# A change to a kernel

A Trainium2 kernel in raw Bass. Each change is traced through the code before it is run; then its result is given, and at the end why.

## The inputs

From the reference program:

~~~python
kernel_name = 'mk_gnn_preln_d2_gnn_r8_1e8d78'
~~~

The reference program's inputs, by name, type and shape:

~~~text
x: float32 [3750, 256]
src: int32 [120000]
dst: int32 [120000]
edge_type_8: int32 [120000]
L0_gnn_conv_weights: float32 [8, 4, 256, 64]
L0_gnn_attn_l: float32 [8, 4, 64]
L0_gnn_attn_r: float32 [8, 4, 64]
L0_gnn_h_bias: float32 [256]
L1_gnn_basis: float32 [4, 256, 256]
L1_gnn_comp: float32 [8, 4]
L1_gnn_loop_w: float32 [256, 256]
L1_gnn_h_bias: float32 [256]
L1_gnn_ln_gamma: float32 [256]
L1_gnn_ln_beta: float32 [256]
~~~

## The kernel

This version passes the check below. Parts that the changes do not touch are left out, as marked.

~~~python
from contextlib import ExitStack
import concourse.bass as bass
import numpy as np
from concourse import mybir
N, E, D, NREL, NH, HD = 3750, 120000, 256, 8, 4, 64
NB = 30
TAIL = N - (NB - 1) * 128
PAIRS = (E + NB * 255) // 256
CH = 2 * PAIRS
G = 32
GROUPS = [(k, min(G, CH - k)) for k in range(0, CH, G)]
KT = -(-CH // 128)
ER, EC = 125, 960
EP = E + 128
ROW0 = D + NH
FAR = 1048576.0
NEG = -1e30
CUT = 1e31
BIG = float(2.0**100)
F32, I32, BF16, FR = mybir.dt.float32, mybir.dt.int32, mybir.dt.bfloat16, mybir.dt.float32r
UPPER = -4096
ALU = mybir.AluOpType
ACT = mybir.ActivationFunctionType
AX = mybir.AxisListType.X
VE, TE = mybir.EngineType.DVE, mybir.EngineType.PE
class Queue:
    def __init__(self, sem, lag=0):
        self.items, self.sem, self.n, self.lag = [], sem, 0, lag
    def __call__(self, fn, *waits):
        if self.lag and self.n >= self.lag:
            waits = (*waits, (self.sem, self.n + 1 - self.lag))
        self.n += 1
        self.items.append((fn, waits, (self.sem, 1)))
        return (self.sem, self.n)
    def quiet(self, fn, *waits):
        self.items.append((fn, waits, None))
    def dma(self, stream, fn, *waits):
        stream[1] += 16
        self.items.append((fn, waits, (stream[0], 16)))
        return (stream[0], stream[1])
    def last(self):
        return (self.sem, self.n)
    def play(self, eng):
        seen = {}
        for fn, waits, inc in self.items:
            for w in waits:
                if w is not None and seen.get(w[0].num, 0) < w[1]:
                    eng.wait_ge(w[0], w[1])
                    seen[w[0].num] = w[1]
            ins = fn(eng)
            if inc is not None:
                ins.then_inc(inc[0], inc[1])
def program(nc, x, src, dst, et, w0, al, ar, hb0, basis, comp, loopw, hb1, gam, bet, out):
    tab0 = nc.dram_tensor("tab0", [NB * 128 * NREL, ROW0], F32).ap()
    tab1 = nc.dram_tensor("tab1", [NB * 128 * NREL, D], F32).ap()
    w1d = nc.dram_tensor("w1d", [128, 18 * 256], F32).ap()
    sdst = nc.dram_tensor("sdst", [EP, 1], F32).ap()
    skey = nc.dram_tensor("skey", [EP, 1], F32).ap()
    okey = nc.dram_tensor("okey", [E], F32).ap()
    place = nc.dram_tensor("place", [N, 1], F32).ap()
    dlt = nc.dram_tensor("dlt", [KT * 128, 128], BF16).ap()
    rtot = nc.dram_tensor("rtot", [ER], F32).ap()
    ctx = ExitStack()
    with ctx:
        def sb(name, shape, dt=F32):
            return ctx.enter_context(nc.sbuf_tensor(name, shape, dt))
        def sem(name):
            return ctx.enter_context(nc.semaphore(name))
        def stream(name):
            return [sem(name), 0]
        def over(name, shape, dt, at):
            return nc.alloc_sbuf_tensor_at(name, shape, dt, offset=at)[tuple(slice(None) for _ in shape)]
        X = sb("X", [128, NB, D])
        acc_at = nc.sbuf_base
        ACC = sb("ACC", [128, NB * ROW0])
        z_at = nc.sbuf_base
        Z = sb("Z", [128, 2 * G * ROW0])
        FE = Z[:, :].rearrange("p (s k f) -> p s k f", s=2, f=ROW0)
        ST = Z[:, 0:2 * NREL * ROW0].rearrange("p (s r f) -> p s r f", s=2, f=ROW0)
        z0 = 2 * NREL * ROW0
        W0 = Z[:, z0:z0 + 4096].rearrange("p (c n) -> p c n", c=2)
        BAS = Z[:, z0 + 4096:z0 + 6144].rearrange("p (c b o) -> p c b o", c=2, b=4)
        PRD = Z[:, z0 + 6144:z0 + 8192]
        ALR = Z[:, z0 + 8192:z0 + 12288].rearrange("p (a n) -> p a n", a=2)
        OHZ = sb("OHZ", [128, 2 * G * 128])
        OH = OHZ[:, :].rearrange("p (s k d) -> p s k d", s=2, d=128)
        W1 = OHZ[:, 0:4608].rearrange("p (c n) -> p c n", c=2)
        DLB = OHZ[:, G * 128:].bitcast(BF16).rearrange("p (s k e) -> p s k e", s=2, e=128)
        DN, SN, TN, KN, JN = (OHZ[0:ER, EC * i:EC * (i + 1)] for i in range(5))
        TK = OHZ[:, 4800:5824].rearrange("p (t e) -> p t e", e=128)
        TL = OHZ[:, 5824:6848].rearrange("p (t e) -> p t e", e=128)
        H = OHZ[:, 6848:7360].rearrange("p (s f) -> p s f", s=2)
        HT = OHZ[:, 7360:7872].rearrange("p (s f) -> p s f", s=2)
        ER3 = sb("ER3", [128, 3, NB * 32], BF16)
        idb = sb("idb", [128, 128], BF16)
        DL = sb("DL", [128, KT * 128], BF16)
        KI = sb("KI", [128, KT * 128], I32)
        TD = sb("TD", [128, KT, 128])
        iob = sb("iob", [128, 128])
        ident = sb("ident", [128, 128])
        sel = sb("sel", [128, 4, 128])
# ... lines 102 to 104 left out
        rows = sb("rows", [128, 4, D])
        cmp_ = sb("cmp", [128, 32])
        wel = sb("wel", [128, 2, 64])
        weh = sb("weh", [128, 2, 64], FR)
        wex = sb("wex", [128, 2, 64], FR)
        WH = (over("wh0", [128, 2, 2048], FR, acc_at), over("wh1", [128, 2, 2304], FR, z_at + 4 * z0))
        WX = (over("wx0", [128, 2, 2048], FR, z_at + 4 * z0 + 32768), over("wx1", [128, 2, 2304], FR, z_at + 4 * z0 + 18432))
        HX = (over("hx0", [128, 2, 2, 256], FR, acc_at + 16384), over("hx1", [128, 2, 2, 256], FR, z_at + 4 * z0 + 36864))
        HM = [t[:, a:a + 512].rearrange("p (s f) -> p s f", s=2) for t, a in ((ACC, 5120), (OHZ, 5632))]
        MT = (ACC[:, 5632:7680], OHZ[:, 4608:5632])
# ... lines 115 to 143 left out
        TH = sb("TH", [128, G, NREL])
        ERM = sb("ERM", [128, G, 32])
        TLB = ERM[:, 0:16, :].rearrange("p k r -> p (k r)").bitcast(BF16).rearrange("p (t e) -> p t e", e=128)
        ERS = sb("ERS", [128, G * 4])
        EV = sb("EV", [128, G * 4])
        E2 = sb("E2", [128, G * 4])
        DTS = sb("DTS", [128, 128])
        QQ = sb("QQ", [128, 129])
        FW = sb("FW", [128, 128])
        BW = sb("BW", [128, 128])
        MX = sb("MX", [128, 128])
        ZR = sb("ZR", [128, 128])
        EX = sb("EX", [128, 128])
        PK = sb("PK", [128, 4])
        RV = sb("RV", [1, 4, 128])
        cont = sb("cont", [1, 128])
        sing = sb("sing", [1, 128])
        MK = sb("MK", [1, 4, 128])
        sf = sb("sf", [1, 128])
        tb = sb("tb", [1, 128])
        CF = sb("CF", [1, 2, 128])
        CC = sb("CC", [128, 2])
# ... lines 166 to 170 left out
        nxt = sb("nxt", [ER, 1])
        vio = sb("vio", [1, 1])
        flag = sb("flag", [1, 1], I32)
        qi = TH[0:ER, :, :].rearrange("p k r -> p (k r)").bitcast(I32).rearrange("p (a q) -> p a q", a=2)
        qf_ = ERM[0:ER, 0:16, :].rearrange("p k r -> p (k r)").rearrange("p (a q) -> p a q", a=4)
        qc = sb("qc", [ER, 8])
        qn = sb("qn", [ER, 2], I32)
        qs = FW[0:ER, 0:60].rearrange("p (a n) -> p a n", a=2)
        PB = [ctx.enter_context(nc.psum_tensor(f"PB{i}", [128, 512], F32)) for i in range(8)]
        V, S, P = (Queue(sem(f"s_{n}"), lag=2) for n in ("dve", "act", "pool"))
        T, Y = (Queue(sem(f"s_{n}")) for n in ("pe", "sp"))
        d_e, d_w, d_m = (stream(f"d_{n}") for n in ("edges", "weights", "misc"))
        d_x = [stream(f"d_x{i}") for i in range(4)]
        d_key, d_dst, d_off, d_w1 = (stream(f"d_{n}") for n in ("key", "dst", "off", "w1"))
        d_dlt = stream("d_dlt")
        d_dlb = [stream("d_dlb0"), stream("d_dlb1")]
        d_tab = [stream("d_tab0"), stream("d_tab1")]
        d_fe = [stream("d_fe0"), stream("d_fe1")]
        d_out = stream("d_out")
        def v(fn, *w):
            return V(fn, V.last(), *w)
        zx = V(lambda e: e.memset(X[:, NB - 1, :], 0.0))
        zn = V(lambda e: e.memset(nxi[:, :], 1 << 20))
        full = (NB - 1) * 128
        got_x = {}
        def load_x(i, a, b):
            t = Y.dma(d_x[i], lambda e: e.dma_start(X[:, a:b, :], x[a * 128:b * 128, :].rearrange("(b p) f -> p b f", p=128)))
            got_x.update({k: t for k in range(a, b)})
        load_x(0, 0, 6)
        Y.dma(d_e, lambda e: e.dma_start(DN.bitcast(I32), dst.rearrange("(p c) -> p c", c=EC)))
        Y.dma(d_e, lambda e: e.dma_start(SN.bitcast(I32), src.rearrange("(p c) -> p c", c=EC)))
        Y.dma(d_e, lambda e: e.dma_start(nxi[0:ER - 1, :], dst[EC:E].rearrange("(p c) -> p c", c=EC)[:, 0:1]), zn)
        got_e = Y.dma(d_e, lambda e: e.dma_start(TN.bitcast(I32), et.rearrange("(p c) -> p c", c=EC)))
        load_x(1, 6, 14)
        load_x(2, 14, NB - 1)
        got_x[NB - 1] = Y.dma(d_x[3], lambda e: e.dma_start(X[0:TAIL, NB - 1, :], x[full:N, :]), zx)
        wv = w0.rearrange("r h (c p) d -> c p (r h) d", p=128)
        for c in range(2):
            S.dma(d_w, lambda e, c=c: e.dma_start(
                W0[:, c, :].rearrange("p (a d) -> p a d", d=HD), wv[c]))
        for a, t in enumerate((al, ar)):
            got_w = S.dma(d_w, lambda e, a=a, t=t: e.dma_start(
                ALR[:, a, :], t.rearrange("(o r) h d -> o (r h d)", o=1).to_broadcast([128, 2048])))
        for c in range(2):
            S.dma(d_m, lambda e, c=c: e.dma_start(
                BAS[:, c, :, :], basis.rearrange("b (c p) o -> c p b o", p=128)[c]))
        S.dma(d_m, lambda e: e.dma_start(
            cmp_[:, :], comp.rearrange("(o r) b -> o (r b)", o=1).to_broadcast([128, 32])))
        for i, t in enumerate((hb0, hb1, gam, bet)):
            got_m = S.dma(d_m, lambda e, i=i, t=t: e.dma_start(
                rows[:, i, :], t.rearrange("(o n) -> o n", o=1).to_broadcast([128, D])))
        P(lambda e: e.memset(ident[:, :], 0.0))
        P(lambda e: e.memset(sel[:, :, :], 0.0))
        P(lambda e: e.memset(ones[:, :], 1.0))
        P(lambda e: e.memset(zer[:, :], 0.0))
        P(lambda e: e.memset(QQ[:, :], 0.0))
        P(lambda e: e.memset(gdl[:, :], -1.0))
        P(lambda e: e.memset(sp4[:, :], 0.0))
# ... lines 229 to 242 left out
        V(lambda e: e.tensor_copy(
            sel9[:, :].rearrange("p (h k) -> p h k", h=4),
            sel[:, (k9 // 32) % 4, :].rearrange("p (h k) -> p h k", k=32)[:, :, 0:n9]), consts)
        def norm_scale(a, b):
            v(lambda e: e.tensor_scalar(ve[:, a:b], mv[:, a:b, 1], 1e-5, None, ALU.add))
            t = S(lambda e: e.activation(sd[:, a:b], ve[:, a:b], ACT.Sqrt), V.last())
            V(lambda e: e.reciprocal(rs[:, a:b], sd[:, a:b]), t)
            return v(lambda e: e.scalar_tensor_tensor(nmr[:, a:b], mv[:, a:b, 0], -1.0, rs[:, a:b], ALU.mult, ALU.mult))
        def split(raw, hi, rest, tmp, *waits):
            m = V(lambda e: e.tensor_scalar(tmp.bitcast(I32), raw.bitcast(I32), UPPER, None, ALU.bitwise_and), V.last(), *waits)
            a = S(lambda e: e.activation(hi, tmp, ACT.Copy), m)
            return a, v(lambda e: e.tensor_tensor(rest, raw, tmp, ALU.subtract))
        for a in range(2):
            for c in range(2):
                v(lambda e, a=a, c=c: e.tensor_tensor(PRD, W0[:, c, :], ALR[:, a, :], ALU.mult), got_w)
                got_wel = v(lambda e, a=a, c=c: e.tensor_reduce(
                    wel[:, c, 32 * a:32 * a + 32], PRD.rearrange("p (n d) -> p n d", d=HD), AX, ALU.add))
        w0_split = {}
        def flat(t):
            return t.rearrange("p c n -> p (c n)")
        norm0 = {}
        def first_norm(k):
            if k in norm0:
                return norm0[k]
            a = k
            b = min(i for i in (6, 14, NB) if i > a)
            for k in range(a, b):
                V(lambda e, k=k: e.bn_stats(st6[:, k, :], X[:, k, :]), got_x[k])
                v(lambda e, k=k: e.bn_aggr(mv[:, k, :], st6[:, k, :]))
            t = norm_scale(a, b)
            norm0.update({k: t for k in range(a, b)})
            return t
        first_norm(0)
        split_e = split(flat(wel[:, :, :]), flat(weh[:, :, :]), flat(wex[:, :, :]), MT[0][:, 0:128])
        for j in range(4):
            for c in range(2):
                i = 2 * j + c
                w0_split[j, c] = split(W0[:, c, 512 * j:512 * j + 512], WH[0][:, c, 512 * j:512 * j + 512],
                                       WX[0][:, c, 512 * j:512 * j + 512],
                                       MT[0][:, 512 * (i % 4):512 * (i % 4) + 512], w0_split[j - 2, c][0] if j > 1 else split_e[0])
        q_c, q_a = [sem(f"q_c{i}") for i in range(2)], [sem(f"q_a{i}") for i in range(2)]
        q_l, q_g, q_s, q_p = ([sem(f"q_{n}{i}") for i in range(2)] for n in "lgsp")
        q_0, q_1 = sem("q_0"), sem("q_1")
        def sort_if_needed(e):
            di, dr = qi[:, 1, 0:1], qi[:, 0, 0:ER]
            drf, eq, tree, lower = (qf_[:, i, :] for i in range(4))
            dcf, tot, rank, cnt, new, key, last, pos = (qc[:, i:i + 1] for i in range(8))
            def hold(s, to):
                e.wait_ge(s, to)
                e.sem_inc(q_1, 1)
            def chain(s, base):
                done = [0]
                def link(ins):
                    ins.then_inc(s, 1)
                    done[0] += 1
                    hold(s, base + done[0])
                return link, done
            def total(link, to):
                w = 64
                while w:
                    link(e.tensor_tensor(tree[:, 0:w], tree[:, 0:w], tree[:, w:2 * w], ALU.add))
                    w //= 2
                link(e.tensor_copy(to, tree[:, 0:1]))
            def piece(i, second):
                link, done = chain(q_c[second], i * (28 if second else 26))
                e.dma_start(di, dst[bass.ds(i * ER, ER)].rearrange("(p o) -> p o", o=1)).then_inc(q_l[second], 16)
                e.dma_start(dr, dst[bass.ds(i * ER, ER)].rearrange("(o q) -> o q", o=1).to_broadcast([ER, ER]))\
                    .then_inc(q_l[second], 16)
                if second:
                    e.dma_start(key, okey[bass.ds(i * ER, ER)].rearrange("(p o) -> p o", o=1)).then_inc(q_l[second], 16)
                hold(q_l[second], (i + 1) * (48 if second else 32))
                e.indirect_dma_start(cnt, None, place, bass.IndirectOffsetOnAxis(ap=di, axis=0)).then_inc(q_g[second], 16)
                link(e.tensor_copy(dcf, di))
# ... lines 316 to 318 left out
                total(link, tot)
                link(e.tensor_tensor(tree, eq, lower, ALU.mult))
                total(link, rank)
                hold(q_g[second], (i + 1) * 16)
                link(e.tensor_tensor(new, cnt, tot, ALU.add))
                link(e.tensor_tensor(last, tot, rank, ALU.subtract))
                link(e.tensor_scalar(last, last, 1.0, 8192.0, ALU.subtract, ALU.mult))
                link(e.tensor_tensor(last, last, dcf, ALU.add))
                link(e.tensor_copy(qn[:, 0:1], last))
                e.indirect_dma_start(place, bass.IndirectOffsetOnAxis(ap=qn[:, 0:1], axis=0), new, None,
                                     bounds_check=N - 1, oob_is_err=False).then_inc(q_s[second], 16)
# ... lines 330 to 336 left out
                hold(q_s[second], (i + 1) * 16)
                assert done[0] == (28 if second else 26), done
            with e.If(e.value_load(flag[0:1, 0:1], min_val=0, max_val=E) > 0):
                link, done = chain(q_a[0], 0)
                link(e.memset(drf, -1.0))
                link(e.memset(lower, 1.0))
# ... lines 343 to 359 left out
                e.wait_ge(q_0, 48)
                e.dma_start(eq[:, 0:ER], rtot.rearrange("(o q) -> o q", o=1).to_broadcast([ER, ER])).then_inc(q_0, 16)
                e.wait_ge(q_0, 64)
                link(e.memset(tree, 0.0))
                link(e.tensor_tensor(tree[:, 0:ER], eq[:, 0:ER], lower[:, 0:ER], ALU.mult))
                total(link, tot)
                link(e.tensor_copy(qs[:, 1 - a, 0:1], tot))
# ... lines 367 to 369 left out
                with e.Fori(0, E // ER) as i:
                    piece(i, 1)
        state = {}
        def edge_steps():
            k = V(lambda e: e.scalar_tensor_tensor(KN, SN.bitcast(I32), 8.0, TN.bitcast(I32), ALU.mult, ALU.add), got_e)
            f = V(lambda e: e.tensor_copy(JN, DN.bitcast(I32)), got_e)
            Y.dma(d_key, lambda e: e.dma_start(skey[0:E, 0].rearrange("(p c) -> p c", c=EC), KN), k)
            Y.dma(d_key, lambda e: e.dma_start(okey.rearrange("(p c) -> p c", c=EC), KN), k)
            Y.dma(d_dst, lambda e: e.dma_start(sdst[0:E, 0].rearrange("(p c) -> p c", c=EC), JN), f)
            yield
            pad = V(lambda e: e.memset(SN[0:1, 0:128], 0.0), k)
            pad2 = V(lambda e: e.memset(SN[0:1, 128:256], FAR), k)
            stored_k = Y.dma(d_key, lambda e: e.dma_start(skey[E:EP, 0].rearrange("(p c) -> p c", p=1), SN[0:1, 0:128]), pad)
            stored_d = Y.dma(d_dst, lambda e: e.dma_start(sdst[E:EP, 0].rearrange("(p c) -> p c", p=1), SN[0:1, 128:256]), pad2)
            V(lambda e: e.tensor_copy(stt[:, 0:1], zer[:, 0:1]), consts)
            for b in range(1, NB):
                v(lambda e, b=b: e.tensor_scalar(TN, JN, 128.0 * b, 0.0, ALU.is_lt, ALU.add,
                                                 accum_out=cnp[0:ER, b:b + 1]), f)
                if b % 4 == 0:
                    yield
            v(lambda e: e.tensor_copy(nxt[:, :], nxi[:, :]))
            v(lambda e: e.scalar_tensor_tensor(TN[:, 0:EC - 1], JN[:, 0:EC - 1], 0.0, JN[:, 1:EC], ALU.add, ALU.is_gt,
                                               accum_out=cnp[0:ER, 30:31]))
            v(lambda e: e.tensor_tensor(cnp[0:ER, 31:32], JN[:, EC - 1:EC], nxt[:, :], ALU.is_gt))
            m = T(lambda e: e.matmul(PB[5][:, 256:288], ones[0:ER, :], cnp[0:ER, 0:32], start=True, stop=True),
                  V.last(), consts, state["free5"])
            V(lambda e: e.tensor_copy(stt[:, 0:NB], PB[5][:, 256:256 + NB]), m)
            v(lambda e: e.memset(stt[:, NB:NB + 1], float(E)))
            V(lambda e: e.tensor_reduce(vio[:, :], PB[5][0:1, 286:288], AX, ALU.add), m)
            state["flag"] = v(lambda e: e.tensor_copy(flag[:, :], vio[:, :]))
            state["free5"] = V.last()
            v(lambda e: e.scalar_tensor_tensor(nbf[:, :], stt[:, 1:NB + 1], 255.0, stt[:, 0:NB], ALU.add, ALU.subtract))
            v(lambda e: e.tensor_copy(nbi[:, :], nbf[:, :]))
# ... lines 403 to 405 left out
            v(lambda e: e.tensor_tensor(bse[:, :], inc[:, :], nch[:, :], ALU.subtract))
            v(lambda e: e.scalar_tensor_tensor(bse[:, :], bse[:, :], -128.0, stt[:, 0:NB], ALU.mult, ALU.add))
            yield
            kb = kid[:, :].unsqueeze(2).to_broadcast([128, KT, NB])
            def over(t):
                return t[:, :].unsqueeze(1).to_broadcast([128, KT, NB])
            v(lambda e: e.tensor_tensor(t830[:, :, :], over(inc), kb, ALU.is_le))
            v(lambda e: e.tensor_reduce(bk[:, :], t830[:, :, :], AX, ALU.add))
            v(lambda e: e.tensor_tensor(t830[:, :, :], over(io30),
                                        bk[:, :].unsqueeze(2).to_broadcast([128, KT, NB]), ALU.is_equal))
            v(lambda e: e.tensor_tensor(t830[:, :, :], t830[:, :, :], over(bse), ALU.mult))
            v(lambda e: e.tensor_reduce(off[:, :], t830[:, :, :], AX, ALU.add))
            v(lambda e: e.scalar_tensor_tensor(off[:, :], kid[:, :], 128.0, off[:, :], ALU.mult, ALU.add))
            v(lambda e: e.tensor_scalar(off[:, :], off[:, :], float(E), None, ALU.min))
            o = v(lambda e: e.tensor_copy(offi[:, :], off[:, :]))
            v(lambda e: e.tensor_scalar(lo[:, :], bk[:, :], 128.0, None, ALU.mult))
            b_ = v(lambda e: e.tensor_scalar(bkc[:, :], bk[:, :], float(NB - 1), None, ALU.min))
            m = T(lambda e: e.transpose(PB[5][0:KT, 256:384], bkc[:, :], ident[:, :]), b_, consts, state["free5"])
            V(lambda e: e.tensor_copy(bkt[:, :], PB[5][0:KT, 256:384]), m)
            v(lambda e: e.tensor_scalar(b32[:, :], bkt[:, 0:128:2], float(ROW0), None, ALU.mult))
            v(lambda e: e.tensor_scalar(b260[:, :], b32[:, 1:64:2], 16, None, ALU.logical_shift_left))
            v(lambda e: e.tensor_tensor(b260[:, :], b260[:, :], b32[:, 0:64:2], ALU.bitwise_or))
            state["blocks"] = v(lambda e: e.tensor_scalar(b32[:, :], bkt[:, 0:128:2], 32.0, None, ALU.mult))
            state["free5"] = V.last()
            yield
            P.quiet(sort_if_needed, state["flag"], stored_d, stored_k)
            for t in range(KT):
                at = bass.IndirectOffsetOnAxis(ap=offi[:, t:t + 1], axis=0)
                P.dma(d_off, lambda e, t=t, at=at: e.indirect_dma_start(TD[:, t, :], None, sdst, at), o, stored_d)
                got = P.dma(d_off, lambda e, t=t, at=at: e.indirect_dma_start(TK[:, t, :], None, skey, at), o, stored_k)
            for _ in range(4):
                yield
            loc = V(lambda e: e.tensor_tensor(TL[:, :, :], TD[:, :, :],
                                              lo[:, :].unsqueeze(2).to_broadcast([128, KT, 128]), ALU.subtract), got)
            cl = v(lambda e: e.tensor_copy(TLB[:, :, :], TL[:, :, :]))
            state["dlt"] = Y.dma(d_dlt, lambda e: e.dma_start(dlt.rearrange("(t p) e -> p t e", p=128), TLB[:, :, :]), cl)
            for t in range(KT):
                m1 = T(lambda e, t=t: e.transpose(PB[5][:, 256:384], TL[:, t, :], ident[:, :]), loc, state["free5"])
                m2 = T(lambda e, t=t: e.transpose(PB[5][:, 384:512], TK[:, t, :], ident[:, :]), got, state["free5"])
                V(lambda e, t=t: e.tensor_copy(DL[:, 128 * t:128 * t + 128], PB[5][:, 256:384]), m1, m2)
                state["free5"] = V(lambda e, t=t: e.tensor_copy(KI[:, 128 * t:128 * t + 128], PB[5][:, 384:512]), m2)
                yield
            state["edges"] = V.last()
        def w1_steps():
            for c in range(2):
                for r in range(NREL):
                    o = PRD[:, 256 * r:256 * r + 256]
                    V(lambda e, c=c, r=r, o=o: e.tensor_scalar(o, BAS[:, c, 0, :], cmp_[:, 4 * r:4 * r + 1], None, ALU.mult),
                      got_m, got_wel, state.get("w1"))
                    for b in range(1, 4):
                        last = v(lambda e, c=c, r=r, b=b, o=o: e.scalar_tensor_tensor(
                            o, BAS[:, c, b, :], cmp_[:, 4 * r + b:4 * r + b + 1], o, ALU.mult, ALU.add))
                    yield
                state["w1"] = Y.dma(d_w1, lambda e, c=c: e.dma_start(w1d[:, 2304 * c:2304 * c + 2048], PRD), last)
        for c in range(2):
            Y.dma(d_w1, lambda e, c=c: e.dma_start(w1d[:, 2304 * c + 2048:2304 * c + 2304],
                                                   loopw.rearrange("(c p) o -> c p o", p=128)[c]))
        def table(layer, got_wts, norm, side=()):
            hx, hm, wh, wx = HX[layer], HM[layer], WH[layer], WX[layer]
            side = list(side)
            width = ROW0 if layer == 0 else D
            dst_tab = (tab0, tab1)[layer].rearrange("(b p r) f -> b p r f", p=128, r=NREL)
            tr, cp, hh, free, done, hi = {}, {}, {}, {}, {}, {}
            def head(b):
                s = b % 2
                hh[b] = S(lambda e: e.activation(H[:, s, :], X[:, b, :], ACT.Relu, bias=nmr[:, b:b + 1],
                                                 scale=rs[:, b:b + 1]),
                          norm(b), tr.get(b - 2), done.get(b - 2))
                for c in range(2):
                    tr[b] = T(lambda e, c=c: e.transpose(PB[6 + s][:, 128 * c:128 * c + 128],
                                                         H[:, s, 128 * c:128 * c + 128], ident[:, :]),
                              hh[b], consts, cp.get(b - 2))
                t = PB[6 + s][:, 0:256]
                m = V(lambda e: e.tensor_scalar(hm[:, s, :].bitcast(I32), t.bitcast(I32), UPPER, None, ALU.bitwise_and),
                      tr[b], hi.get(b - 2))
                hi[b] = S(lambda e: e.activation(hx[:, 0, s, :], hm[:, s, :], ACT.Copy), m, free.get(("mm", b - 2)))
                cp[b] = v(lambda e: e.tensor_tensor(hx[:, 1, s, :], t, hm[:, s, :], ALU.subtract),
                          free.get(("mm", b - 2)))
            def product(b, o, n, parts, *waits):
                s, last = b % 2, None
                for i in range(2):
                    for c in range(2):
                        for u in range(2 - i):
                            last = T(lambda e, i=i, c=c, u=u: e.matmul(
                                o, hx[:, i, s, 128 * c:128 * c + 128], parts[u](c),
                                start=(i == 0 and c == 0 and u == 0), stop=(i == 1 and c == 1)),
                                hi[b], cp[b], *waits)
                return last
            def rows_of(b, j):
                s = b % 2
                m = product(b, PB[j][:, :], 512, [lambda c, w=w: w[:, c, 512 * j:512 * j + 512] for w in (wh, wx)],
                            *got_wts[j, 0], *got_wts[j, 1], free.get((j, b - 1)))
                o, i = ST[:, s, 2 * j:2 * j + 2, 0:D], PB[j][:, :].rearrange("p (r f) -> p r f", r=2)
                if j < 2:
                    free[(j, b)] = V(lambda e: e.tensor_copy(o, i), m, stored.get(b - 2))
                else:
                    free[(j, b)] = S(lambda e: e.activation(o, i, ACT.Copy), m, stored.get(b - 2))
            def tail(b):
                s = b % 2
                n = 64 if layer == 0 else 256
                m = product(b, PB[4][:, 0:n], n, [lambda c, w=w: w[:, c, :] if layer == 0 else w[:, c, 2048:2304]
                                                  for w in ((weh, wex) if layer == 0 else (wh, wx))],
                            *got_wts[4, 0], *got_wts[4, 1], free.get((4, b - 1)))
                free[("mm", b)] = m
                if layer == 0:
                    V(lambda e: e.tensor_copy(ST[:, s, :, D:ROW0], PB[4][:, 0:32].rearrange("p (r h) -> p r h", h=4)), m)
                    cols, rest = slice(32 * b, 32 * b + 32), (PB[4][:, 32:64], EV[:, 0:32], EV[:, 32:64])
                    for i in range(3):
                        v(lambda e, i=i: e.tensor_copy(ER3[:, i, cols], rest[i]), m)
                        if i < 2:
                            v(lambda e, i=i: e.tensor_tensor(rest[i + 1], rest[i], ER3[:, i, cols], ALU.subtract))
                    free[(4, b)] = V.last()
                else:
                    a = ACC[:, ROW0 * b:ROW0 * b + D]
                    V(lambda e: e.tensor_tensor(a, PB[4][:, 0:D], H[:, s, :], ALU.add), m, hh[b])
                    free[(4, b)] = V.last()
                    done[b] = v(lambda e: e.tensor_tensor(a, a, rows[:, 1, :], ALU.add))
                stored[b] = Y.dma(d_tab[s], lambda e: e.dma_start(
                    dst_tab[b], ST[:, s, :, 0:width]), free[(3, b)], V.last())
            stored = {}
            head(0)
            for b in range(NB):
                rows_of(b, 0)
                rows_of(b, 1)
                if b + 1 < NB:
                    head(b + 1)
                rows_of(b, 2)
                rows_of(b, 3)
                tail(b)
                norm(min(b + 3, NB - 1))
                if b >= 1:
                    for g in side:
                        next(g, None)
            for g in side:
                for _ in g:
                    pass
            return [stored[NB - 2], stored[NB - 1]], T.last(), S.last()
        state["free5"] = None
        w0_split.update({(4, c): split_e for c in range(2)})
        stored, pe_done, act_done = table(0, w0_split, first_norm, [edge_steps(), w1_steps()])
        ready0 = [*stored, pe_done, act_done, state["w1"], state["edges"], state["dlt"], V.last(), (d_key[0], d_key[1]), (d_dst[0], d_dst[1])]
        NG = len(GROUPS)
        summed = {}
        def fetch(g, tab, width, *waits):
            k0, n = GROUPS[g]
            for k in range(n):
                at = bass.IndirectOffsetOnAxis(ap=KI[:, k0 + k:k0 + k + 1], axis=0)
                t = P.dma(d_fe[g % 2], lambda e, k=k, at=at: e.indirect_dma_start(
                    FE[:, g % 2, k, 0:width], None, tab, at), summed.get((g - 2, k // 8)), *waits)
            return t
        places, banks, bank_free, pend = {}, (6, 7, 1), [None, None, None], []
        turn = 0
        def load_places(g):
            k0, n = GROUPS[g]
            top = (NB - 1) * ROW0
            def load(e):
                two = nc.values_load_multi_w_load_instructions(
                    b260[k0 // 128:k0 // 128 + 1, k0 % 128 // 4:(k0 % 128 + n) // 4], engines=[VE],
                    min_val=0, max_val=top << 16 | top)[1]
                places[g] = [nc.s_assert_within(e.snap(h), 0, top, skip_runtime_bounds_check_because=
                                                "a half is the offset of one of NB blocks")
                             for t in two for h in (t & 65535, t >> 16)]
            V.quiet(load)
        def flush():
            while pend:
                pend.pop(0)[1]()
        def pairs(g, first, end, width, slot, ready):
            nonlocal turn
            for q in range(first, end):
# ... lines 575 to 585 left out
                def add(q=q, p=p, m=m, j=j):
                    def go(e):
                        a = ACC[:, bass.ds(places[g][q], width)]
                        return e.tensor_tensor(a, a, p, ALU.add)
                    bank_free[j] = v(go, m)
                pend.append((j, add))
# ... lines 592 to 595 left out
        def load_targets(g, *waits):
            k0, n = GROUPS[g]
            dlb[g] = Y.dma(d_dlb[g % 2], lambda e: e.dma_start(
                DLB[:, g % 2, 0:n, :].rearrange("p k e -> p (k e)"),
                dlt[k0:k0 + n, :].rearrange("(o k) e -> o (k e)", o=1).to_broadcast([128, n * 128])), *waits)
        def turned(g):
            n = GROUPS[g][1]
            d = DLB[:, g % 2, 0:n, :].rearrange("p k e -> p (k e)")
            oht[g] = V(lambda e: e.tensor_scalar(d, d, kid[:, 0:1], None, ALU.is_equal), dlb[g])
        lanes = {}
        def load_lanes(g):
            k0, n = GROUPS[g]
            T.quiet(lambda e: lanes.update({g: nc.values_load_multi_w_load_instructions(
                b32[k0 // 128:k0 // 128 + 1, k0 % 128 // 2:(k0 % 128 + n) // 2], engines=[TE],
                min_val=0, max_val=(NB - 1) * 32)[1]}))
        def target_scores(g):
            n = GROUPS[g][1]
            for q in range(n // 2):
                for k in (2 * q, 2 * q + 1):
                    for i in range(3):
                        m = T(lambda e, q=q, k=k, i=i: e.matmul(
                            PB[2 + k // 16][:, 32 * (k % 16):32 * (k % 16) + 32], DLB[:, g % 2, k, :],
                            ER3[:, i, bass.ds(lanes[g][q], 32)], start=(i == 0), stop=(i == 2)), oht[g], ps_er)
                er_done[g, q // 8] = m
                yield
        def onehots(g, c):
            nonlocal ps_oh
            n = GROUPS[g][1]
            w = min(8, n - c)
            p = PB[0][:, :].bitcast(BF16)[:, 0:128 * w]
            for k in range(w):
                t = T(lambda e, k=k: e.transpose(p[:, 128 * k:128 * k + 128], DLB[:, g % 2, c + k, :], idb[:, :]),
                      oht[g], ps_oh)
            ps_oh = S(lambda e: e.activation(OH[:, 0, c:c + w, :].rearrange("p k d -> p (k d)"), p, ACT.Copy), t)
            for k in range(c, c + w):
                ohs[g, k] = ps_oh
            return t
        def types(g):
            nonlocal ps_er
            k0, n = GROUPS[g]
            V(lambda e: e.tensor_scalar(ki7[:, 0:n], KI[:, k0:k0 + n], 7, None, ALU.bitwise_and), V.last())
            v(lambda e: e.tensor_tensor(TH[:, 0:n, :], ki7[:, 0:n].unsqueeze(2).to_broadcast([128, n, NREL]),
                                        iob[:, 0:NREL].unsqueeze(1).to_broadcast([128, n, NREL]), ALU.is_equal))
            for c in range(0, n, 16):
                w = min(16, n - c)
                ps_er = v(lambda e, c=c, w=w: e.tensor_tensor(
                    ERM[:, c:c + w, :].rearrange("p k (r h) -> p (k r) h", h=4),
                    PB[2 + c // 16][:, 0:32 * w].rearrange("p (a h) -> p a h", h=4),
                    TH[:, c:c + w, :].rearrange("p k r -> p (k r)").unsqueeze(2).to_broadcast([128, w * NREL, 4]),
                    ALU.mult), er_done[g, c // 16])
            v(lambda e: e.tensor_reduce(ERS[:, 0:4 * n].rearrange("p (k h) -> p k h", h=4),
                                        ERM[:, 0:n, :].rearrange("p k (r h) -> p k h r", h=4), AX, ALU.add))
        def head_rows(n):
            return (lambda t: t.rearrange("p (h k) -> p h k", h=4),
                    lambda t: t.rearrange("p (h k) -> p h k", h=4)[:, :, 0],
                    lambda t: t.rearrange("p (h k) -> p h k", h=4)[:, :, n - 1])
        c0, cgv, g0, m0, fz, fe, fm, s0 = (g4[:, i, :] for i in range(8))
        def targets(g):
            nonlocal et_free, row_free
            k0, n = GROUPS[g]
            R = 4 * n
            hk, first, final = head_rows(n)
            sl = sel[:, (k0 // 32) % 4, :] if n == G else sel9[:, :]
            d = T(lambda e: e.matmul(PB[4][0:R, 128:256], sl, TD[:, k0 // 128, :], start=True, stop=True), et_free)
            et_free = V(lambda e: e.tensor_scalar(DTS[0:R, :], PB[4][0:R, 128:256], BIG, None, ALU.mult), d, V.last())
            v(lambda e: e.tensor_tensor(QQ[0:R, 1:128], DTS[0:R, 0:127], DTS[0:R, 1:128], ALU.subtract))
            pk = V(lambda e: e.tensor_copy(PK[0:R, 2:4], DTS[0:R, 0:128:127]))
# ... lines 663 to 675 left out
            v(lambda e: e.tensor_copy(gdl[:, :], final(dl)))
            V(lambda e: e.tensor_tensor(ga, co, si, ALU.mult))
            V(lambda e: e.tensor_tensor(hk(gb)[:, :, 0:n - 1], hk(si)[:, :, 0:n - 1], hk(co)[:, :, 1:n], ALU.mult))
            V(lambda e: e.tensor_scalar(ga, ga, 1.0, CUT, ALU.subtract, ALU.mult))
            V(lambda e: e.tensor_scalar(hk(gb)[:, :, 0:n - 1], hk(gb)[:, :, 0:n - 1], 1.0, CUT, ALU.subtract, ALU.mult))
            yield
            V(lambda e: e.tensor_scalar(mf, co, 1.0, CUT, ALU.subtract, ALU.mult))
            V(lambda e: e.tensor_copy(s0, first(ga)))
            V(lambda e: e.tensor_copy(c0, first(mf)))
# ... lines 685 to 687 left out
        def attend(g, fetched):
# ... lines 689 to 692 left out
            v(lambda e: e.tensor_tensor(EV[:, 0:R].rearrange("p (h k) -> p k h", h=4), FE[:, s, 0:n, D:ROW0],
                                        ERS[:, 0:R].rearrange("p (k h) -> p k h", h=4), ALU.add), fetched)
            ev = v(lambda e: e.scalar_tensor_tensor(E2[:, 0:R], EV[:, 0:R], 0.2, EV[:, 0:R], ALU.mult, ALU.max))
            m = T(lambda e: e.transpose(PB[4][0:R, 0:128], E2[:, 0:R], ident[:, :]), ev, et_free)
            et_, etr = PB[4][0:R, 0:128], PB[4][0:R, 127::-1]
# ... lines 698 to 711 left out
            L, B = RV[:, 0, 0:R], RV[:, 1, 0:R]
# ... lines 713 to 745 left out
        def scale_rows(g, c):
            s, w = g % 2, min(8, GROUPS[g][1] - c)
            f = FE[:, s, c:c + w, 0:D].rearrange("p k (h d) -> p k h d", h=4)
            t = V(lambda e: e.tensor_tensor(
                f, f, FE[:, s, c:c + w, D:ROW0].unsqueeze(3).to_broadcast([128, w, 4, HD]), ALU.mult), et_free)
            for k in range(c, c + w):
                scaled[g, k] = t
        def rescale(g):
            reg = {}
            def load(e):
                reg[0] = places[g][0]
                reg[1] = e.snap(reg[0] + D, min_val=D, max_val=(NB - 1) * ROW0 + D)
            def scale(e):
                a = ACC[:, bass.ds(reg[0], D)].rearrange("p (h d) -> p h d", h=4)
                return e.tensor_tensor(a, a, F4[:, :].unsqueeze(2).to_broadcast([128, 4, HD]), ALU.mult)
            def scale4(e):
                a = ACC[:, bass.ds(reg[1], 4)]
                return e.tensor_tensor(a, a, F4[:, :], ALU.mult)
# ... lines 764 to 766 left out
        def weighted(g, first, end):
            yield from pairs(g, first, end, ROW0, 0, lambda k: (scaled[g, k], ohs[g, k]))
# ... lines 769 to 786 left out
        def run(gen, steps=None):
            while steps is None or steps > 0:
                if next(gen, gen) is gen:
                    return
                if steps is not None:
                    steps -= 1
# ... lines 793 to 834 left out
        def finish(b):
            s = b % 2
            a = ACC[:, ROW0 * b:ROW0 * b + D].rearrange("p (h d) -> p h d", h=4)
            v(lambda e: e.tensor_scalar(dn4[:, s, :], ACC[:, ROW0 * b + D:ROW0 * (b + 1)], 1e-30, None, ALU.max))
            v(lambda e: e.reciprocal(rc4[:, s, :], dn4[:, s, :]))
            v(lambda e: e.tensor_tensor(H0[:, s, :].rearrange("p (h d) -> p h d", h=4), a,
                                        rc4[:, s, :].unsqueeze(2).to_broadcast([128, 4, HD]), ALU.mult))
            v(lambda e: e.tensor_tensor(H0[:, s, :], H0[:, s, :], rows[:, 0, :], ALU.add), got_m)
            v(lambda e: e.tensor_tensor(X[:, b, :], X[:, b, :], H0[:, s, :], ALU.add))
            v(lambda e: e.bn_stats(st6[:, b, :], X[:, b, :]))
            v(lambda e: e.bn_aggr(mv[:, b, :], st6[:, b, :]))
            return norm_scale(b, b + 1)
        norm1 = {b: finish(b) for b in range(3)}
        for j in range(5):
            n = slice(512 * j, min(512 * j + 512, 2304))
            for c in range(2):
                w1_split[j, c] = split(W1[:, c, n], WH[1][:, c, n], WX[1][:, c, n], MT[1][:, 512 * c:512 * c + n.stop - n.start],
                                       got_w1, w1_split[j - 1, c][0] if j else None)
        def norm(b):
            if b not in norm1:
                norm1[b] = finish(b)
            return norm1[b]
        stored, pe_done, act_done = table(1, w1_split, norm)
        ready1 = [*stored, pe_done, act_done, V.last()]
        def onehot(g, *waits):
            k0, n = GROUPS[g]
            return V(lambda e: e.tensor_tensor(
                OH[:, g % 2, 0:n, :], DL[:, k0:k0 + n].unsqueeze(2).to_broadcast([128, n, 128]),
                iob[:, :].unsqueeze(1).to_broadcast([128, n, 128]), ALU.is_equal), *waits)
        summed.clear()
        got = {0: fetch(0, tab1, D, *ready1), 1: fetch(1, tab1, D, *ready1)}
# ... lines 866 to 895 left out
        def _(eng):
            Y.play(eng)
        @block.gpsimd
        def _(eng):
            P.play(eng)
        @block.vector
        def _(eng):
            V.play(eng)
        @block.scalar
        def _(eng):
            S.play(eng)
        @block.tensor
        def _(eng):
            T.play(eng)
_INS = ['x', 'src', 'dst', 'edge_type_8', 'L0_gnn_conv_weights', 'L0_gnn_attn_l', 'L0_gnn_attn_r', 'L0_gnn_h_bias',
        'L1_gnn_basis', 'L1_gnn_comp', 'L1_gnn_loop_w', 'L1_gnn_h_bias', 'L1_gnn_ln_gamma', 'L1_gnn_ln_beta']
def kernel(**inputs):
# ... lines 913 to 916 left out
    for name in _INS:
        a = np.ascontiguousarray(inputs[name])
        arrays[f"in_{name}"] = a
        args.append(nc.dram_tensor(f"in_{name}", a.shape, mybir.dt.from_np(a.dtype), kind="ExternalInput").ap())
    o = nc.dram_tensor("out_0", (N, D), F32, kind="ExternalOutput").ap()
# ... lines 922 to 925 left out
~~~

## The check

Each version is built for the chip and then run in the instruction-level simulator with its race detector on. The run must end, and the outputs must be finite and agree with the reference within bounds. A version can fail by a data race, a semaphore race, a deadlock, NaN or inf, wrong values, a read of memory that it has not written, or a refusal by the build. The simulator fills memory that was never written with NaN and refuses most reads of bytes that still belong to an earlier tile.

## Change 1, to the kernel above

~~~diff
--- before.py
+++ after.py
@@ -180,6 +180,7 @@
         V, S, P = (Queue(sem(f"s_{n}"), lag=2) for n in ("dve", "act", "pool"))
         T, Y = (Queue(sem(f"s_{n}")) for n in ("pe", "sp"))
         d_e, d_w, d_m = (stream(f"d_{n}") for n in ("edges", "weights", "misc"))
+        d_a = stream("d_attn")
         d_x = [stream(f"d_x{i}") for i in range(4)]
         d_key, d_dst, d_off, d_w1 = (stream(f"d_{n}") for n in ("key", "dst", "off", "w1"))
         d_dlt = stream("d_dlt")
@@ -206,10 +207,10 @@
         got_x[NB - 1] = Y.dma(d_x[3], lambda e: e.dma_start(X[0:TAIL, NB - 1, :], x[full:N, :]), zx)
         wv = w0.rearrange("r h (c p) d -> c p (r h) d", p=128)
         for c in range(2):
-            S.dma(d_w, lambda e, c=c: e.dma_start(
+            got_w = S.dma(d_w, lambda e, c=c: e.dma_start(
                 W0[:, c, :].rearrange("p (a d) -> p a d", d=HD), wv[c]))
         for a, t in enumerate((al, ar)):
-            got_w = S.dma(d_w, lambda e, a=a, t=t: e.dma_start(
+            got_a = S.dma(d_a, lambda e, a=a, t=t: e.dma_start(
                 ALR[:, a, :], t.rearrange("(o r) h d -> o (r h d)", o=1).to_broadcast([128, 2048])))
         for c in range(2):
             S.dma(d_m, lambda e, c=c: e.dma_start(
@@ -252,11 +253,16 @@
             m = V(lambda e: e.tensor_scalar(tmp.bitcast(I32), raw.bitcast(I32), UPPER, None, ALU.bitwise_and), V.last(), *waits)
             a = S(lambda e: e.activation(hi, tmp, ACT.Copy), m)
             return a, v(lambda e: e.tensor_tensor(rest, raw, tmp, ALU.subtract))
-        for a in range(2):
-            for c in range(2):
-                v(lambda e, a=a, c=c: e.tensor_tensor(PRD, W0[:, c, :], ALR[:, a, :], ALU.mult), got_w)
-                got_wel = v(lambda e, a=a, c=c: e.tensor_reduce(
-                    wel[:, c, 32 * a:32 * a + 32], PRD.rearrange("p (n d) -> p n d", d=HD), AX, ALU.add))
+        def fold():
+            done = [None, None]
+            for i in range(8):
+                a, c, u = i // 4, i // 2 % 2, i % 2
+                n, o = slice(1024 * u, 1024 * u + 1024), 32 * a + 16 * u
+                m = P(lambda e, n=n, a=a, c=c: e.tensor_tensor(PRD[:, n], W0[:, c, n], ALR[:, a, n], ALU.mult),
+                      got_w, got_a, done[u])
+                done[u] = V(lambda e, n=n, c=c, o=o: e.tensor_reduce(
+                    wel[:, c, o:o + 16], PRD[:, n].rearrange("p (n d) -> p n d", d=HD), AX, ALU.add), m)
+            return done[1]
         w0_split = {}
         def flat(t):
             return t.rearrange("p c n -> p (c n)")
@@ -273,13 +279,15 @@
             norm0.update({k: t for k in range(a, b)})
             return t
         first_norm(0)
-        split_e = split(flat(wel[:, :, :]), flat(weh[:, :, :]), flat(wex[:, :, :]), MT[0][:, 0:128])
         for j in range(4):
             for c in range(2):
                 i = 2 * j + c
                 w0_split[j, c] = split(W0[:, c, 512 * j:512 * j + 512], WH[0][:, c, 512 * j:512 * j + 512],
                                        WX[0][:, c, 512 * j:512 * j + 512],
-                                       MT[0][:, 512 * (i % 4):512 * (i % 4) + 512], w0_split[j - 2, c][0] if j > 1 else split_e[0])
+                                       MT[0][:, 512 * (i % 4):512 * (i % 4) + 512], w0_split[j - 2, c][0] if j > 1 else None, got_w)
+            if j == 1:
+                got_wel = fold()
+        split_e = split(flat(wel[:, :, :]), flat(weh[:, :, :]), flat(wex[:, :, :]), MT[0][:, 0:128], w0_split[2, 0][0])
         q_c, q_a = [sem(f"q_c{i}") for i in range(2)], [sem(f"q_a{i}") for i in range(2)]
         q_l, q_g, q_s, q_p = ([sem(f"q_{n}{i}") for i in range(2)] for n in "lgsp")
         q_0, q_1 = sem("q_0"), sem("q_1")
@@ -385,7 +393,7 @@
             for b in range(1, NB):
                 v(lambda e, b=b: e.tensor_scalar(TN, JN, 128.0 * b, 0.0, ALU.is_lt, ALU.add,
                                                  accum_out=cnp[0:ER, b:b + 1]), f)
-                if b % 4 == 0:
+                if b % 2 == 0:
                     yield
             v(lambda e: e.tensor_copy(nxt[:, :], nxi[:, :]))
             v(lambda e: e.scalar_tensor_tensor(TN[:, 0:EC - 1], JN[:, 0:EC - 1], 0.0, JN[:, 1:EC], ALU.add, ALU.is_gt,
@@ -450,11 +458,11 @@
             for c in range(2):
                 for r in range(NREL):
                     o = PRD[:, 256 * r:256 * r + 256]
-                    V(lambda e, c=c, r=r, o=o: e.tensor_scalar(o, BAS[:, c, 0, :], cmp_[:, 4 * r:4 * r + 1], None, ALU.mult),
+                    P(lambda e, c=c, r=r, o=o: e.tensor_scalar(o, BAS[:, c, 0, :], cmp_[:, 4 * r:4 * r + 1], None, ALU.mult),
                       got_m, got_wel, state.get("w1"))
                     for b in range(1, 4):
-                        last = v(lambda e, c=c, r=r, b=b, o=o: e.scalar_tensor_tensor(
-                            o, BAS[:, c, b, :], cmp_[:, 4 * r + b:4 * r + b + 1], o, ALU.mult, ALU.add))
+                        last = P(lambda e, c=c, r=r, b=b, o=o: e.scalar_tensor_tensor(
+                            o, BAS[:, c, b, :], cmp_[:, 4 * r + b:4 * r + b + 1], o, ALU.mult, ALU.add), P.last())
                     yield
                 state["w1"] = Y.dma(d_w1, lambda e, c=c: e.dma_start(w1d[:, 2304 * c:2304 * c + 2048], PRD), last)
         for c in range(2):
@@ -466,11 +474,13 @@
             width = ROW0 if layer == 0 else D
             dst_tab = (tab0, tab1)[layer].rearrange("(b p r) f -> b p r f", p=128, r=NREL)
             tr, cp, hh, free, done, hi = {}, {}, {}, {}, {}, {}
-            def head(b):
+            def relu(b):
                 s = b % 2
                 hh[b] = S(lambda e: e.activation(H[:, s, :], X[:, b, :], ACT.Relu, bias=nmr[:, b:b + 1],
                                                  scale=rs[:, b:b + 1]),
                           norm(b), tr.get(b - 2), done.get(b - 2))
+            def head(b):
+                s = b % 2
                 for c in range(2):
                     tr[b] = T(lambda e, c=c: e.transpose(PB[6 + s][:, 128 * c:128 * c + 128],
                                                          H[:, s, 128 * c:128 * c + 128], ident[:, :]),
@@ -523,7 +533,10 @@
                 stored[b] = Y.dma(d_tab[s], lambda e: e.dma_start(
                     dst_tab[b], ST[:, s, :, 0:width]), free[(3, b)], V.last())
             stored = {}
+            for b in range(2):
+                relu(b)
             head(0)
+            norm(2)
             for b in range(NB):
                 rows_of(b, 0)
                 rows_of(b, 1)
@@ -532,6 +545,8 @@
                 rows_of(b, 2)
                 rows_of(b, 3)
                 tail(b)
+                if b + 2 < NB:
+                    relu(b + 2)
                 norm(min(b + 3, NB - 1))
                 if b >= 1:
                     for g in side:
~~~

### Trace

1. The hunks in order.
   - A new stream `d_attn` (`d_a`) is added.
   - The two `W0` loads stay on `d_w` and define `got_w`. The two `ALR` loads move to `d_a` and define `got_a`.
   - `fold()` replaces the product and reduce loop: GpSimd multiplies into halves of `PRD`, and VectorE reduces into `wel`.
   - The `W0` splits for j = 0, 1 now come before `fold()`, and those for j = 2, 3 after it. `split_e` comes last.
   - The `cnp` loop yields on every second b.
   - `w1_steps` moves its arithmetic to the P queue, on `PRD`, `BAS` and `cmp_`.
   - `head` is cut into `relu` and `head`. `relu(0)` and `relu(1)` come up front, `norm(2)` is added, and `relu(b + 2)` follows `tail(b)`. These touch `H`, slots b % 2.

2. Stream counts. `d_w` has two DMAs, so `got_w` is 32. `d_a` also has two, so `got_a` is 32. Each of these two waits needs the full sum of everything put on its semaphore. The Trainium skill (DMA: Bandwidth & Descriptors) says an intermediate value proves nothing about which bytes landed; 32 of 32 is the full count. But `got_w` used to be 64 and to cover `ALR` too. It now covers `W0` only.

3. Coverage of `fold`. At i = 0, a, c, u = 0, 0, 0, with columns 0:1024 and o = 0. At i = 3 they are 0, 1, 1, with columns 1024:2048 and o = 16. At i = 7 they are 1, 1, 1, with o = 48. Each half has 1024/64 = 16 sums, so `wel[:, c, 0:64]` is filled once. `done[u]` protects each `PRD` half from the GpSimd write two trips later. The operands are F32 in SBUF, which GpSimd can reach.

4. Does anything alias the operands that `fold` reads? `ALR = Z[:, z0 + 8192:z0 + 12288]`, which in bytes starts at `z_at + 4 * z0 + 32768`. `WX[0]` is `over("wx0", [128, 2, 2048], FR, z_at + 4 * z0 + 32768)`. Its length is 2 * 2048 * 4 = 16384 bytes, and `ALR` is 4096 * 4 = 16384 bytes. The two are the same bytes: `WX[0][:, c, n]` is `ALR[:, c, n]`.
   In the old order every product had read `ALR` before the first split wrote `WX[0]`, through the `V.last()` chain.

5. Now the new splits by hand, for j = 0, c = 0. `m` is a V `tensor_scalar` from `W0[:, 0, 0:512]` to `MT[0][:, 0:512]`, waiting on `V.last()` and `got_w`. The `rest` result is written by `v(lambda e: e.tensor_tensor(rest, raw, tmp, ALU.subtract))`, whose only extra wait is `V.last()`. It writes `WX[0][:, 0, 0:512]`, which is `ALR[:, 0, 0:512]`.
   The other loading side is `got_a = S.dma(d_a, ...)`, writing `ALR[:, 0, :]`. Does any wait carry `d_a` to V before that subtract? `first_norm(0)` waits on `got_x` and on the S `Sqrt`. S issued the attention DMAs earlier, but the Sqrt's increment marks its own completion, not that of a DMA. The skill's DMA text says the completion semaphore is the ordering an author has. The first V wait that could imply `d_a` is the reduce in `fold`, through `m`, and that comes after the j = 0, 1 splits. So the DMA write and the VectorE write to the same SBUF bytes are unordered.

6. A second pair on those bytes. `fold` i = 0 on GpSimd reads `ALR[:, 0, 0:1024]` with waits `got_w, got_a, done[0]`, where `done[0]` is `None`. V wrote both 512-column pieces of that range at j = 0 and j = 1. P has no V wait here: its lag wait is on its own semaphore, and the printed memsets before it wait on nothing from V. Read and write are therefore unordered as well. The left-out setup lines could carry a P wait on V, but they precede these splits in program construction and cannot name their counts.
   If V lands last, `wel` is built from residuals of `W0` instead of attention weights. If the DMA lands last, `WX[0]` columns 0:1024 hold attention weights. Either would also give wrong values.

7. Do j = 2, 3 collide with `fold` too? They write `WX[0][:, c, 1024:2048]`, read by GpSimd at odd i. The V reduces of `fold` are queued before these splits, each waits on its GpSimd product, and `V.last()` is `done[1]`. All eight products are finished first, so this part closes.

8. `split_e` uses `MT[0][:, 0:128]`, last used at i = 4, that is j = 2, c = 0. `w0_split[2, 0][0]` covers S's read, and `V.last()` covers V's subtract. `wel` is complete by the same chain. Closed.

9. `w1_steps` on P. The first write to `PRD` waits on `got_wel`, the eighth reduce; since V runs in order, the seventh is done too. `P.last()` chains each product on `o`. For c = 1, `state["w1"]` is 48 on `d_w1`: two `loopw` loads plus the c = 0 store, again the full sum so far. `last` is a P token, so the store waits on P. The Trainium skill does not say whether `scalar_tensor_tensor` is accepted on GpSimd; nothing printed decides it.

10. `relu` and `head`. `relu(b + 2)` overwrites slot b % 2 after `tr.get(b)`, the transposes that read `H`. In layer 1 it also waits on `done[b]`, set in `tail(b)` after V adds `H`. `norm(b + 2)` is already made: `norm(2)` before the loop, then `norm(min(b + 3, NB - 1))` in the trip before. At b = 27 `relu(29)` is the last one. No S wait points at a V instruction queued behind it in a cycle. Closed.

11. The yields change only interleaving: b = 2, 4, ..., 28 gives 14 pauses, and the final `for _ in g` drains what remains. Partly left-out `edge_steps` lines do not bear on this.

12. Weighing. The overlay of `WX[0]` on `ALR` decides it. The VectorE subtract of split (0, 0) meets the attention-weight DMA with no ordering, and the GpSimd product then reads the same bytes with no ordering after V. Both are missing edges on every schedule, so the race detector should report them ahead of any output comparison; wrong values would be the consequence. The forecast is a data race.

Verdict before the run: it fails with a data race (chance of passing: 2 in 100).

### Result

The version was refused by the build.

~~~text
ValueError: I-409: Engine Pool is invalid for TensorScalarPtr instruction. Must be DVE. A scalar_tensor_tensor runs only on the Vector engine (DVE), and the compiler refuses the program. Use nc.vector.scalar_tensor_tensor
  line 913, in program: @block.gpsimd
  line 915, in _: P.play(eng)
  line 50, in play: ins = fn(eng)
  line 464, in <lambda>: last = P(lambda e, c=c, r=r, b=b, o=o: e.scalar_tensor_tensor(
~~~

## Trying a fix

The build says that Pool cannot run the TensorScalarPtr form which `scalar_tensor_tensor` uses, and asks for DVE. The change put that call on `P` in `w1_steps`. The traceback reaches it through `P.play(eng)` and `ins = fn(eng)`; step 9 left its legality open. The three accumulating calls per `r` must return to `v`, the first waiting on the Pool `tensor_scalar` that writes `o`; that line was not named and stays. The last VectorE token then guards the store. This refusal hid the race of steps 5 and 6: `WX[0]` occupies the bytes of `ALR`, so the splits at j = 0, 1 need an edge after `got_a` and the products. `fold()` before the split loop supplies both through its reduces. No other printed Pool compute line uses `scalar_tensor_tensor`.

~~~diff
--- before.py
+++ after.py
@@ -280,4 +280,5 @@
             return t
         first_norm(0)
+        got_wel = fold()
         for j in range(4):
             for c in range(2):
@@ -286,6 +287,4 @@
                                        WX[0][:, c, 512 * j:512 * j + 512],
                                        MT[0][:, 512 * (i % 4):512 * (i % 4) + 512], w0_split[j - 2, c][0] if j > 1 else None, got_w)
-            if j == 1:
-                got_wel = fold()
         split_e = split(flat(wel[:, :, :]), flat(weh[:, :, :]), flat(wex[:, :, :]), MT[0][:, 0:128], w0_split[2, 0][0])
         q_c, q_a = [sem(f"q_c{i}") for i in range(2)], [sem(f"q_a{i}") for i in range(2)]
@@ -459,9 +458,9 @@
                 for r in range(NREL):
                     o = PRD[:, 256 * r:256 * r + 256]
-                    P(lambda e, c=c, r=r, o=o: e.tensor_scalar(o, BAS[:, c, 0, :], cmp_[:, 4 * r:4 * r + 1], None, ALU.mult),
+                    m = P(lambda e, c=c, r=r, o=o: e.tensor_scalar(o, BAS[:, c, 0, :], cmp_[:, 4 * r:4 * r + 1], None, ALU.mult),
                       got_m, got_wel, state.get("w1"))
                     for b in range(1, 4):
-                        last = P(lambda e, c=c, r=r, b=b, o=o: e.scalar_tensor_tensor(
-                            o, BAS[:, c, b, :], cmp_[:, 4 * r + b:4 * r + b + 1], o, ALU.mult, ALU.add), P.last())
+                        last = v(lambda e, c=c, r=r, b=b, o=o: e.scalar_tensor_tensor(
+                            o, BAS[:, c, b, :], cmp_[:, 4 * r + b:4 * r + b + 1], o, ALU.mult, ALU.add), m)
                     yield
                 state["w1"] = Y.dma(d_w1, lambda e, c=c: e.dma_start(w1d[:, 2304 * c:2304 * c + 2048], PRD), last)
~~~

VectorE accepts the accumulating call, and its wait on `m` carries `got_m`, `got_wel` and the earlier store from Pool. Every split now follows eight reduces, hence all reads of `ALR` and its loads. The new Pool-to-VectorE waits point only at work queued earlier, so no cycle is visible. Remaining risks are a later refusal of the Pool `tensor_scalar` with its pointer scalar, or a hidden fault around the moved `relu` calls; both look small. Chance of passing: 84 in 100.

The patched version passed the check.

The pass confirms that VectorE accepts the three multiply-adds and Pool the `tensor_scalar`. The patch cures the refusal; it was not run on a chip. It gives up those multiply-adds on Pool and the overlap of the j = 0, 1 splits with `fold()`. The move of `fold()` was not tested alone, so "This refusal hid the race" rests on the printed waits, not on a run. The c = 0 splits needed only the a = 0 products before them.

## Why change 1 failed

The rule comes from the message: this fused operation belongs to the Vector engine alone. Before the change the lines obeyed it because `v` queued them on VectorE. The build checks this as `play` issues each instruction, so nothing had been simulated.

The overlay has its own rule, though no run reported it: bytes of `ALR` may be reused as `WX[0]` only after their load and after the products that read them. The old order supplied both.

On a chip. The build refuses this version, so no program exists and nothing reaches a chip.

The trace in hindsight. Step 9 stopped at the right line and left open whether Pool accepts the operation. Step 12 then left it out of the ranking. Every `scalar_tensor_tensor` printed in the passing kernel is queued through `V` or `v`, a warning though not a proof. A build refusal comes before any race report, so forecasting a data race as the result was wrong.

The overlay in steps 4 to 6 recounts correctly, and the printed waits leave that race open. No version with the race left in reached the simulator; the patched version passed with `fold()` moved ahead of the splits.

To carry over. When a change moves an instruction to another engine's queue, settle whether that engine accepts that exact operation before weighing any ordering fault. An unsettled `scalar_tensor_tensor` on Pool belongs in the ranking as a build refusal, which comes before any race.
